# A change to a kernel

A Trainium2 kernel in raw Bass. Each change is traced through the code before it is run; then its result is given, and at the end why.

## The inputs

From the reference program:

~~~python
kernel_name = 'mk_adaln_ffn_d2_seqx_r4_0d8ace'
~~~

The reference program's inputs, by name, type and shape:

~~~text
x: float32 [128, 64, 1024]
itok_B_0_15: int32 [128]
itok_B_6_15: int32 [128]
L0_cond_weights: float32 [16, 64, 64]
L0_ffn_W_base: float32 [1024, 1024]
L0_ffn_b_base: float32 [1024]
L0_ffn_W_router: float32 [8, 1024]
L0_ffn_A: float32 [8, 16, 1024]
L0_ffn_B: float32 [8, 1024, 16]
L1_cond_base_weight: float32 [1024, 1024]
L1_cond_base_bias: float32 [1024]
L1_cond_lora_A_w: float32 [32, 16, 1024]
L1_cond_lora_B_w: float32 [32, 1024, 16]
L1_ffn_weight: float32 [1024, 1024]
L1_ffn_bias: float32 [1024]
L1_ffn_input_scale: float32 [1]
L1_ffn_weight_scale: float32 [1]
~~~

## The kernel

This version passes the check below. Parts that the changes do not touch are left out, as marked.

~~~python
from contextlib import ExitStack
import numpy as np
import concourse.bass as bass
from concourse import mybir
F32 = mybir.dt.float32
F32R = mybir.dt.float32r
BF16 = mybir.dt.bfloat16
U32 = mybir.dt.uint32
I32 = mybir.dt.int32
ALU = mybir.AluOpType
ACT = mybir.ActivationFunctionType
AXIS = mybir.AxisListType
P = 128
BATCH, CH, D = 128, 64, 1024
TILES = BATCH * CH // P
PER_TILE = P // CH
KC = D // P
HALF = 512
EXPERTS, RANK = 8, 16
ER = EXPERTS * RANK
LORA_SCALE = 2.0
LORAS = 32
LR = PER_TILE * RANK
G0_START = (0, 392, 776)
G0_WIDTH = (392, 384, 384)
G0_OUT = (ER + EXPERTS, 0, 0)
G0_COL = (0, 256, 640)
W0_COLS = ER + EXPERTS + D
G1_BASE = (320, 352, 352)
G1_COL = (0, 320, 672)
G1_AT = tuple(LR + c for c in G1_COL)
W1_COLS = LR + D
STACK = 3 * LR + 2
ROUND_C = 1.5 * 2.0 ** 20
MIN_NORMAL = 2.0 ** -6
OVERFLOW_C = float(np.float32(2.0 ** 127 / 235.0))
WQ_COLS = 256
WQ_PIECES = D * D // P // WQ_COLS
WQ_FIRST_TILE = 2
WQ_STEPS = 6
PREP_TILES = WQ_FIRST_TILE + WQ_PIECES
POOL_PIECES_A_TILE = 2
RING = 4
UNROLLED = -(-PREP_TILES // RING) * RING
def pairs_to(t):
    return (t + 1) // 2 + 1
def wq_piece(t):
    return t - WQ_FIRST_TILE if WQ_FIRST_TILE <= t < PREP_TILES else None
def build(nc, x, ids0, ids1, wc, m0, b0, b_base, w1t, base_bias, a1, b1, wf, bias2, s_in, s_w, out):
    x_t = x.rearrange("b c t -> (b c) t").rearrange("(n p) t -> n p t", p=P)
    out_t = out.rearrange("b c t -> (b c) t").rearrange("(n p) t -> n p t", p=P)
    x1_dram = nc.dram_tensor("x1_scratch", (TILES, P, D), F32, kind="Internal").ap()
    x1t_dram = nc.dram_tensor("x1t_scratch", (TILES, P, D), F32, kind="Internal").ap()
    a1_dram = nc.dram_tensor("a1_split", (LORAS, P, 2 * KC * RANK), F32, kind="Internal").ap()
    b1_dram = nc.dram_tensor("b1_split", (LORAS * RANK, 2, D), F32, kind="Internal").ap()
    bias_dram = nc.dram_tensor("bias_split", (2, D), F32, kind="Internal").ap()
    b1_ids = b1_dram.rearrange("(i r) s n -> i r s n", r=RANK)
    with ExitStack() as whole:
        def sb(name, shape, dt, stack=whole):
            return stack.enter_context(nc.sbuf_tensor(name, shape, dt))
        def sem(name):
            return whole.enter_context(nc.semaphore(name))
        bank_g = whole.enter_context(nc.psum_tensor("bank_g", [P, 3, 512], F32))
        bank_t = whole.enter_context(nc.psum_tensor("bank_t", [P, 512], F32))
        bank_y = whole.enter_context(nc.psum_tensor("bank_y", [P, 4, 512], F32))
        y_of = (bank_y[:, 2:4, :], bank_y[:, 0:2, :])
        bank_f, bank_l = bank_y[:, 0:2, :], bank_y[:, 2:4, :]
        w1h = sb("w1h", [P, KC * W1_COLS], F32R)
        w1l = sb("w1l", [P, KC * W1_COLS], F32R)
        w1h_k = w1h[:, :].rearrange("p (k n) -> p k n", k=KC)
        w1l_k = w1l[:, :].rearrange("p (k n) -> p k n", k=KC)
        wq = sb("wq", [P, KC, D], BF16)
        slot_mask = sb("slot_mask", [P, LR], F32)
        ids0_sb = sb("ids0_sb", [1, BATCH], I32)
        ids1_sb = sb("ids1_sb", [1, BATCH], I32)
        s_in_sb = sb("s_in_sb", [P, 1], F32)
        s_w_sb = sb("s_w_sb", [P, 1], F32)
        inv_in = sb("inv_in", [P, 1], F32)
        inv_w = sb("inv_w", [P, 1], F32)
        s_out = sb("s_out", [P, 1], F32)
        ones = sb("ones", [P, 1], F32)
        ring = sb("ring", [P, RING, D], F32)
        xbuf, x1buf = ring[:, 0:2, :], ring[:, 2:4, :]
        st_h = sb("st_h", [P, D], F32R)
        st_l = sb("st_l", [P, D], F32R)
        raw = sb("raw", [P, 2, HALF], F32)
        a_raw = raw[:, :, :].rearrange("p b (j c) -> p b j c", j=PER_TILE)
        s_ids = sem("s_ids")
        s_const = sem("s_const")
        mask_set = sem("mask_set")
        ones_set = sem("ones_set")
        s_scale = sem("s_scale")
        with ExitStack() as p1:
            w0h = sb("w0h", [P, KC, W0_COLS], F32R, p1)
            w0l = sb("w0l", [P, KC, W0_COLS], F32R, p1)
            b0h = sb("b0h", [P, D], F32R, p1)
            b0l = sb("b0l", [P, D], F32R, p1)
            x1_blocks = sb("x1_blocks", [P, D], F32, p1)
            wpair = sb("wpair", [P, RING, CH], F32, p1)
            b_base_sb = sb("b_base_sb", [P, D], F32, p1)
            hw = sb("hw", [P, ER], F32, p1)
            hw_parts = sb("hw_parts", [P, 2, ER], F32, p1)
            hwt = sb("hwt", [P, 2, P], F32R, p1)
            wq_val = sb("wq_val", [P, 2, WQ_COLS], F32, p1)
            wq_pow = sb("wq_pow", [P, WQ_COLS], F32, p1)
            wq_nan = wq_pow[:, :].bitcast(BF16)[:, 0:WQ_COLS]
            negmax = sb("negmax", [P, 1], F32, p1)
            esum = sb("esum", [P, 1], F32, p1)
            rsum = sb("rsum", [P, 1], F32, p1)
            top_sum = sb("top_sum", [P, 1], F32, p1)
            top_inv = sb("top_inv", [P, 1], F32, p1)
            expo = sb("expo", [P, EXPERTS], F32, p1)
            probs = sb("probs", [P, 2 * EXPERTS], F32, p1)
            sorted8 = sb("sorted8", [P, 8], F32, p1)
            to_replace = sb("to_replace", [P, 8], F32, p1)
            without_top = sb("without_top", [P, 2 * EXPERTS], F32, p1)
            top_probs = sb("top_probs", [P, EXPERTS], F32, p1)
            wq_raw = wq[:, :, :].rearrange("p k n -> p (k n)").bitcast(F32).rearrange("p (q n) -> p q n", n=HALF)
            stage = [wq_raw[:, q, :] for q in range(KC)]
            stage += [ring[:, RING - 1, q * HALF:(q + 1) * HALF] for q in range(2)]
            stage += [x1_blocks[:, q * HALF:(q + 1) * HALF] for q in range(2)]
            slots = len(stage)
            x_loaded = [sem(f"x_loaded{r}") for r in range(RING)]
            wc_loaded = [sem(f"wc_loaded{r}") for r in range(RING)]
            stage_loaded = [sem(f"stage_loaded{q}") for q in range(slots)]
            w0_hi = sem("w0_hi")
            w0_lo = sem("w0_lo")
            b_base_loaded = sem("b_base_loaded")
            y_ps = sem("y_ps")
            st_ps = [sem(f"st_ps{h}") for h in range(2)]
            st_used = [sem(f"st_used{h}") for h in range(2)]
            hi_done = [sem(f"hi_done{h}") for h in range(2)]
            lo_done = [sem(f"lo_done{h}") for h in range(2)]
            h_ps = sem("h_ps")
            negmax_done = sem("negmax_done")
            exp_done = sem("exp_done")
            rsum_done = sem("rsum_done")
            probs_done = sem("probs_done")
            sorted_done = sem("sorted_done")
            replace_done = sem("replace_done")
            top_sum_done = sem("top_sum_done")
            top_inv_done = sem("top_inv_done")
            without_done = sem("without_done")
            top_done = sem("top_done")
            hw_done = sem("hw_done")
            hw_turned = sem("hw_turned")
            hw_hi_done = sem("hw_hi_done")
            hw_lo_done = sem("hw_lo_done")
            hwt_done = [sem(f"hwt_done{e}") for e in range(2)]
            acc_ps = [sem(f"acc_ps{g}") for g in range(3)]
            xb_done = sem("xb_done")
            x1_done = [sem(f"x1_done{g}") for g in range(3)]
            blocks_done = sem("blocks_done")
            blocks_stored = sem("blocks_stored")
            x1_stored = sem("x1_stored")
            pool_loaded = [sem(f"pool_loaded{b}") for b in range(2)]
            pool_hi = sem("pool_hi")
            pool_lo = sem("pool_lo")
            split_stored = sem("split_stored")
            wq_loaded = [sem(f"wq_loaded{b}") for b in range(2)]
            wq_scaled = sem("wq_scaled")
            wq_step = sem("wq_step")
            w0_units = [("w", g, k) for g in range(2) for k in range(KC)]
            w0_units += [("b", h, 0) for h in range(2)]
            w0_units += [("w", 2, k) for k in range(KC)]
            w0_need = (KC, 2 * KC, len(w0_units))
            def w0_places(unit):
                kind, g, k = unit
                if kind == "b":
                    cols = slice(g * HALF, (g + 1) * HALF)
                    return b0[:, cols], HALF, b0h[:, cols], b0l[:, cols]
                cols = slice(G0_START[g], G0_START[g] + G0_WIDTH[g])
                return m0[k * P:(k + 1) * P, cols], G0_WIDTH[g], w0h[:, k, cols], w0l[:, k, cols]
            pool_units = [("A", u, 0) for u in range(LORAS // 4)]
            pool_units += [("B", r, h) for r in range(LORAS * RANK // P) for h in range(2)]
            pool_units += [("C", 0, 0)]
            tables = len(pool_units)
            pool_units += [("W", k, g) for k in range(KC) for g in range(3)]
            def pool_places(n):
                kind, u, v = pool_units[n]
                if kind == "A":
                    src = a1[4 * u:4 * u + 4].rearrange("i p c -> p i c")
                    to = [a1_dram[4 * u:4 * u + 4, :, s * P:(s + 1) * P].rearrange("i p c -> p i c") for s in range(2)]
                elif kind == "B":
                    src = b1[u * P:(u + 1) * P, v * HALF:(v + 1) * HALF]
                    to = [b1_dram[u * P:(u + 1) * P, s, v * HALF:(v + 1) * HALF] for s in range(2)]
                elif kind == "C":
                    src = base_bias.rearrange("(p c) -> p c", p=P)
                    to = [bias_dram[s].rearrange("(p c) -> p c", p=P) for s in range(2)]
                    cols = slice(n * HALF, n * HALF + D // P)
                    return src, D // P, w1h[:, cols], w1l[:, cols], to
                else:
                    cols = slice(G1_AT[v], G1_AT[v] + G1_BASE[v])
                    src = w1t[u * P:(u + 1) * P, G1_COL[v]:G1_COL[v] + G1_BASE[v]]
                    return src, G1_BASE[v], w1h_k[:, u, cols], w1l_k[:, u, cols], None
                cols = slice(n * HALF, (n + 1) * HALF)
                return src, HALF, w1h[:, cols], w1l[:, cols], to
            def pool_pieces(t):
                return range(POOL_PIECES_A_TILE * t, min(POOL_PIECES_A_TILE * (t + 1), len(pool_units)))
            def wq_place(u):
                per = D // WQ_COLS
                return u // per, slice(u % per * WQ_COLS, (u % per + 1) * WQ_COLS)
        with ExitStack() as p2:
            obuf = sb("obuf", [P, 2, D], F32, p2)
            b_stack = [sb(f"b_stack{b}", [STACK, D], F32R, p2) for b in range(2)]
            h_masked = sb("h_masked", [P, LR], F32, p2)
            h_parts = sb("h_parts", [P, 2, LR], F32, p2)
            ht = sb("ht", [STACK, P], F32R, p2)
            val = sb("val", [P, D], F32, p2)
            power = sb("power", [P, D], F32, p2)
            rounded = sb("rounded", [P, D], BF16, p2)
            nan_or_0 = sb("nan_or_0", [P, D], BF16, p2)
            rq = sb("rq", [P, D], BF16, p2)
            rqt = sb("rqt", [P, D], BF16, p2)
            bias2_sb = sb("bias2_sb", [P, D], F32, p2)
            x1_loaded = [sem(f"x1_loaded{b}") for b in range(2)]
            a_loaded = [sem(f"a_loaded{b}") for b in range(2)]
            b_loaded = [sem(f"b_loaded{b}") for b in range(2)]
            slot_done = sem("slot_done")
            bias2_loaded = sem("bias2_loaded")
            bias_rows = sem("bias_rows")
            h1_ps = sem("h1_ps")
            turned_loaded = [sem(f"turned_loaded{b}") for b in range(2)]
            masked_done = sem("masked_done")
            h_hi_done = sem("h_hi_done")
            ht_ones = sem("ht_ones")
            h_turned = sem("h_turned")
            h_lo_done = sem("h_lo_done")
            ht_done = [sem(f"ht_done{e}") for e in range(2)]
            r_ps = [sem(f"r_ps{g}") for g in range(3)]
            val_done = [sem(f"val_done{g}") for g in range(3)]
            power_done = sem("power_done")
            scaled_done = sem("scaled_done")
            shifted_done = sem("shifted_done")
            rounded_done = sem("rounded_done")
            nan_done = sem("nan_done")
            rq_done = sem("rq_done")
            rqt_in = sem("rqt_in")
            rqt_last_in = [sem(f"rqt_last_in{n}") for n in range(2)]
# ... lines 240 to 243 left out
            def turned(operand, h):
                return operand[:, h * HALF:(h + 1) * HALF].rearrange("p (k a j) -> p k a j", k=KC // 2, a=4)
            def in_blocks(tile, h):
                ordered = tile.rearrange("p (a k j) -> p k a j", a=4, k=KC)
                return ordered[:, h * KC // 2:(h + 1) * KC // 2]
            moves = [[(a, q) for a in part for q in range(4)] for part in ((0,), (1, 2, 3))]
            def move_hw(engine_move, share):
                for a, q in moves[share]:
                    last = engine_move(hwt[32 * q:32 * q + 32, :, 32 * a:32 * a + 32],
                                       hw_parts[32 * a:32 * a + 32, :, 32 * q:32 * q + 32])
                last.then_inc(hwt_done[share], 1)
            def move_h(engine_move, share):
                for a in sorted({a for a, _ in moves[share]}):
                    for s, part in enumerate((0, 1, 0)):
                        last = engine_move(ht[LR * s:LR * (s + 1), 32 * a:32 * a + 32],
                                           h_parts[32 * a:32 * a + 32, part, :])
                last.then_inc(ht_done[share], 1)
            last_parts = (range(0, G1_COL[2] // P), range(G1_COL[2] // P, KC))
            rqt_last = xbuf[:, 0, 0:D // 2].bitcast(BF16)
        with nc.Block() as block:
            @block.sync
            def _(sp):
# ... lines 266 to 268 left out
                def load_cond(t, r):
                    for j in range(PER_TILE):
                        which = sp.value_load(ids0_sb[0:1, bass.ds(PER_TILE * t + j, 1)], min_val=0, max_val=15)
                        rows = slice(j * CH, (j + 1) * CH)
                        sp.dma_start(wpair[rows, r, :],
                                     wc[bass.ds(which, 1)].rearrange("a c d -> (a c) d")).then_inc(wc_loaded[r], 16)
# ... lines 275 to 292 left out
                def load_pool_piece(n):
                    src, width, _, _, _ = pool_places(n)
                    sp.dma_start(raw[:, n % 2, 0:width], src).then_inc(pool_loaded[n % 2], 16)
                def load_wq_piece(u):
                    k, cols = wq_place(u)
                    sp.dma_start(wq_val[:, u % 2, :], wf[k * P:(k + 1) * P, cols])\
                      .then_inc(wq_loaded[u % 2], 16)
# ... lines 300 to 302 left out
                def feed(t):
                    for n in pool_pieces(t):
                        feed_pool(n)
                    feed_wq(wq_piece(t - 1))
                def feed_pool(n):
                    if n is not None:
                        sp.wait_ge(pool_lo, n + 1)
                        kind = pool_units[n][0]
                        _, _, hi, lo, to = pool_places(n)
                        if to:
                            for dram, part in zip(to, (hi.bitcast(F32), lo.bitcast(F32))):
                                if kind == "A":
                                    part = part.rearrange("p (i c) -> p i c", i=4)
                                sp.dma_start(dram, part).then_inc(split_stored, 16)
                        if n + 2 < len(pool_units):
                            load_pool_piece(n + 2)
                def feed_wq(u):
                    if u is not None and u + 2 < WQ_PIECES:
                        sp.wait_ge(wq_step, WQ_STEPS * (u + 1))
                        load_wq_piece(u + 2)
                def tile(t, r, more):
                    sp.wait_ge(x1_done[2], t + 1)
                    sp.dma_start(x1_dram[bass.ds(t, 1)].rearrange("a p n -> (a p) n"),
                                 ring[:, r, :]).then_inc(x1_stored, 16)
                    sp.wait_ge(blocks_done, t + 1)
                    to = x1t_dram[bass.ds(t, 1)].rearrange("o (q i) (a m) -> a (o i) q m", i=32, a=4)
                    for a in range(4):
                        sp.dma_start(to[a], x1_blocks[32 * a:32 * a + 32, :].rearrange("i (q m) -> i q m", q=4))\
                          .then_inc(blocks_stored, 16)
                    if more:
                        sp.wait_ge(x1_stored, 16 * (t + 1))
                        sp.dma_start(ring[:, r, :], x_t[bass.ds(t + RING, 1)].rearrange("a p n -> (a p) n"))\
                          .then_inc(x_loaded[r], 16)
                        load_cond(t + RING, r)
                for t in range(UNROLLED):
                    tile(t, t % RING, True)
                    feed(t)
                with sp.Fori(UNROLLED, TILES - 2 * RING + 1, RING) as i:
                    for r in range(RING):
                        tile(i + r, r, True)
                tile(TILES - 4, 0, False)
                tile(TILES - 3, 1, False)
                def load_turned(t, b):
                    sp.dma_start(xbuf[:, b, :], x1t_dram[bass.ds(t, 1)].rearrange("a p n -> (a p) n"))\
                      .then_inc(turned_loaded[b], 16)
                def load_x1(t, b):
                    sp.dma_start(x1buf[:, b, :], x1_dram[bass.ds(t, 1)].rearrange("a p n -> (a p) n"))\
                      .then_inc(x1_loaded[b], 16)
                def adapter(row, j):
                    return sp.value_load(ids1_sb[0:1, bass.ds(PER_TILE * row + j, 1)], min_val=0, max_val=LORAS - 1)
                def load_a(which, b, j):
                    sp.dma_start(a_raw[:, b, j, :], a1_dram[bass.ds(which, 1)].rearrange("a p c -> (a p) c"))\
                      .then_inc(a_loaded[b], 16)
                def load_b(which, b, j):
                    for s, part in enumerate((0, 0, 1)):
                        row = s * LR + j * RANK
                        sp.dma_start(b_stack[b][row:row + RANK, :].bitcast(F32),
                                     b1_ids[bass.ds(which, 1), :, part, :].rearrange("a r n -> (a r) n"))\
                          .then_inc(b_loaded[b], 16)
                sp.wait_ge(s_ids, 32)
                sp.wait_ge(split_stored, 32 * tables)
                sp.wait_ge(pool_lo, len(pool_units))
                for t in range(2):
                    for j in range(PER_TILE):
                        load_a(adapter(t, j), t, j)
                tile(TILES - 2, 2, False)
                sp.wait_ge(x1_stored, 16 * (TILES - 1))
                sp.wait_ge(blocks_stored, 64 * (TILES - 1))
                load_turned(0, 0)
                load_x1(0, 0)
                tile(TILES - 1, 3, False)
                for b in range(2):
                    sp.dma_start(b_stack[b][3 * LR:STACK, :].bitcast(F32), bias_dram).then_inc(bias_rows, 16)
                load_turned(1, 1)
                for j in range(PER_TILE):
                    load_b(adapter(0, j), 0, j)
                sp.wait_ge(x1_stored, 16 * TILES)
                sp.wait_ge(blocks_stored, 64 * TILES)
                sp.dma_start(bias2_sb[:, :], bias2.partition_broadcast(P)).then_inc(bias2_loaded, 16)
                load_x1(1, 1)
                def store_out(t, b):
                    sp.wait_ge(out_done[1], t + 1)
                    sp.dma_start(out_t[bass.ds(t, 1)].rearrange("a p n -> (a p) n"), obuf[:, b, :])\
                      .then_inc(out_stored[b], 16)
                def turn_rq(to, ks):
                    cols = slice(ks.start * P, ks.stop * P)
                    return sp.dma_start_transpose(to[:, cols].rearrange("p (k n) -> p k n", n=P), rq[:, cols])
                def tile(t, b, first, lag, more):
                    if more >= 1:
                        if not first:
                            sp.wait_ge(r_ps[2], t)
                            sp.wait_ge(slot_done, t)
                        for j in range(PER_TILE):
                            which = adapter(t + 1, j)
                            if not first:
                                load_a(which, 1 - b, j)
                            load_b(which, 1 - b, j)
                    if not first:
                        sp.wait_ge(s_const, 32)
                        sp.wait_ge(rq_done, t)
                        turn_rq(rqt, range(KC)).then_inc(rqt_in, 16)
                    if lag:
                        store_out(t - 2, b)
                    if more == 2:
                        sp.wait_ge(lo_done[1], TILES + t + 1)
                        sp.wait_ge(x1b_done, t + 1)
                        load_turned(t + 2, b)
                        load_x1(t + 2, b)
                tile(0, 0, True, False, 2)
                tile(1, 1, False, False, 2)
                with sp.Fori(2, TILES - 3, 2) as i:
                    tile(i, 0, False, True, 2)
                    tile(i + 1, 1, False, True, 2)
                tile(TILES - 2, 0, False, True, 1)
                tile(TILES - 1, 1, False, True, 0)
                for n, ks in enumerate(last_parts):
                    sp.wait_ge(rq_done, TILES + n)
                    turn_rq(rqt_last, ks).then_inc(rqt_last_in[n], 16)
                store_out(TILES - 2, 0)
                store_out(TILES - 1, 1)
                for b in range(2):
                    sp.wait_ge(out_stored[b], 16 * TILES // 2)
            @block.gpsimd
            def _(pool):
                pool.memset(ones[:, :], 1.0).then_inc(ones_set, 1)
                pool.wait_ge(b_base_loaded, 16)
                def add_bias(pairs, r):
                    pool.wait_ge(y_ps, pairs)
                    pool.tensor_tensor(ring[:, r, :], ring[:, r, :], b_base_sb[:, :], ALU.add).then_inc(xb_done, 1)
                def split(n):
                    _, width, hi, lo, _ = pool_places(n)
                    piece = raw[:, n % 2, 0:width]
                    pool.wait_ge(pool_loaded[n % 2], 16 * (n // 2 + 1))
                    if n == tables:
                        pool.wait_ge(split_stored, 32 * tables)
                    pool.tensor_scalar(hi, piece, 1.0, None, ALU.mult).then_inc(pool_hi, 1)
                    pool.wait_ge(pool_hi, n + 1)
                    pool.tensor_tensor(lo, piece, hi, ALU.subtract).then_inc(pool_lo, 1)
                for t in range(UNROLLED):
                    add_bias(pairs_to(t), t % RING)
                    for n in pool_pieces(t):
                        split(n)
                with pool.Fori(UNROLLED, TILES - RING + 1, RING) as i:
                    half = pool.snap(i // 2)
                    for r in range(RING):
                        add_bias(half + pairs_to(r), r)
                one = ones[:, :].unsqueeze(2)
                def fill_slot(t, b, loads):
                    pool.wait_ge(a_loaded[b], 32 * loads)
                    if not (isinstance(t, int) and t == 0):
                        pool.wait_ge(h1_ps, t)
                    for s, w in enumerate((w1h_k, w1l_k)):
                        to = w[:, :, 0:LR].rearrange("p k (j r) -> p j k r", j=PER_TILE)
                        for j in range(PER_TILE):
                            part = a_raw[:, b, j, s * P:(s + 1) * P].rearrange("p (k r) -> p k r", r=RANK)
                            last = pool.tensor_tensor(to[:, j], part, one.to_broadcast([P, KC, RANK]), ALU.mult)
                    last.then_inc(slot_done, 1)
                pool.wait_ge(ones_set, 1)
                fill_slot(0, 0, 1)
                def tile(t, b, x1_loads, a_loads, stored):
                    if a_loads is not None:
                        fill_slot(t + 1, 1 - b, a_loads)
                    if stored is None:
                        pool.wait_ge(x1_done[2], TILES)
                        pool.wait_ge(bias2_loaded, 16)
                    pool.wait_ge(x1_loaded[b], 16 * x1_loads)
                    if stored is not None:
                        pool.wait_ge(out_stored[b], stored)
                    pool.tensor_tensor(obuf[:, b, :], x1buf[:, b, :], bias2_sb[:, :], ALU.add).then_inc(x1b_done, 1)
                tile(0, 0, 1, 1, None)
                tile(1, 1, 1, 2, None)
                with pool.Fori(2, TILES - 3, 2) as i:
                    half = pool.snap(i // 2)
                    tile(i, 0, half + 1, half + 1, 8 * i)
                    tile(i + 1, 1, half + 1, half + 2, 8 * i)
                tile(TILES - 2, 0, TILES // 2, TILES // 2, 8 * (TILES - 2))
                tile(TILES - 1, 1, TILES // 2, None, 8 * (TILES - 2))
            @block.scalar
            def _(act):
                def copy(to, source):
                    return act.activation(to, source, ACT.Copy)
                def st_hi(t, used):
                    for h in range(2):
                        act.wait_ge(st_ps[h], t + 1)
                        if used is not None:
                            act.wait_ge(st_used[h], used)
                        act.activation(st_h[:, h * HALF:(h + 1) * HALF], bank_t[:, :], ACT.Copy)\
                           .then_inc(hi_done[h], 1)
                for n, unit in enumerate(w0_units):
                    _, width, hi, _ = w0_places(unit)
                    act.wait_ge(stage_loaded[n % slots], 16 * (n // slots + 1))
                    act.activation(hi, stage[n % slots][:, 0:width], ACT.Copy,
                                   scale=LORA_SCALE if unit[0] == "b" else 1.0).then_inc(w0_hi, 1)
                    if n == 1:
                        st_hi(0, None)
                def tile(t, more):
                    act.wait_ge(negmax_done, t + 1)
                    act.activation(expo[:, :], bank_g[:, 0, ER:ER + EXPERTS], ACT.Exp, bias=negmax[:, :],
                                   accum_out=esum[:, :]).then_inc(exp_done, 1)
                    act.wait_ge(hw_lo_done, t + 1)
                    move_hw(copy, 0)
                    if more:
                        st_hi(t + 1, t + 1)
                def scale_weight(u):
                    act.wait_ge(wq_loaded[u % 2], 16 * (u // 2 + 1))
                    val = wq_val[:, u % 2, :]
                    act.activation(val, val, ACT.Copy, scale=inv_w[:, :]).then_inc(wq_scaled, 1)
                for t in range(PREP_TILES):
                    tile(t, True)
                    if t == WQ_FIRST_TILE:
                        act.wait_ge(s_scale, 3)
                    if wq_piece(t) is not None:
                        scale_weight(wq_piece(t))
                with act.Fori(PREP_TILES, TILES - 3, 2) as i:
                    tile(i, True)
                    tile(i + 1, True)
                tile(TILES - 2, True)
                tile(TILES - 1, False)
                def turned_hi(t, b, loads):
                    act.wait_ge(turned_loaded[b], 16 * loads)
                    for h in range(2):
                        act.wait_ge(st_used[h], TILES + t)
                        act.activation(turned(st_h[:, :], h), in_blocks(xbuf[:, b, :], h), ACT.Copy)\
                           .then_inc(hi_done[h], 1)
                turned_hi(0, 0, 1)
                def tile(t, b, lag, loads):
                    act.wait_ge(h_lo_done, t + 1)
                    move_h(copy, 0)
                    if loads is not None:
                        turned_hi(t + 1, 1 - b, loads)
                    if lag:
                        act.wait_ge(rounded_done, t)
                    for g in range(3):
                        act.wait_ge(r_ps[g], t + 1)
                        at = LR if g == 0 else 0
                        act.activation(val[:, G1_COL[g]:G1_COL[g] + G1_BASE[g]],
                                       bank_g[:, g, at:at + G1_BASE[g]], ACT.Copy, scale=inv_in[:, :])\
                           .then_inc(val_done[g], 1)
                tile(0, 0, False, 1)
                tile(1, 1, True, 2)
                with act.Fori(2, TILES - 3, 2) as i:
                    half = act.snap(i // 2)
                    tile(i, 0, True, half + 1)
                    tile(i + 1, 1, True, half + 2)
                tile(TILES - 2, 0, True, TILES // 2)
                tile(TILES - 1, 1, True, None)
            @block.vector
            def _(dve):
                dve.memset(probs[:, :], -1.0).then_inc(probs_done, 1)
                dve.memset(to_replace[:, :], -1.0).then_inc(replace_done, 1)
                dve.memset(slot_mask[:, :], 0.0).then_inc(mask_set, 1)
                dve.wait_ge(mask_set, 1)
                for j in range(PER_TILE):
                    dve.memset(slot_mask[j * CH:(j + 1) * CH, j * RANK:(j + 1) * RANK], 1.0).then_inc(mask_set, 1)
                def turn_y(t, r, pairs, h):
                    if h == 0:
                        dve.wait_ge(y_ps, pairs)
                        if not (isinstance(t, int) and t == 0):
                            dve.wait_ge(lo_done[1], t)
                    else:
                        dve.wait_ge(lo_done[0], t + 1)
                    blocks = y_of[r % 2].rearrange("p j (s k i) -> p k (j s) i", s=2, k=KC)
                    ks = slice(h * KC // 2, (h + 1) * KC // 2)
                    dve.transpose(bank_t[:, :].rearrange("p (k g i) -> p k g i", k=KC // 2, g=4),
                                  blocks[:, ks]).then_inc(st_ps[h], 1)
                def st_lo(t, h):
                    half = slice(h * HALF, (h + 1) * HALF)
                    dve.wait_ge(hi_done[h], t + 1)
                    dve.tensor_tensor(st_l[:, half], bank_t[:, :], st_h[:, half], ALU.subtract)\
                       .then_inc(lo_done[h], 1)
                for n, unit in enumerate(w0_units):
                    _, width, hi, lo = w0_places(unit)
                    dve.wait_ge(w0_hi, n + 1)
                    piece = stage[n % slots][:, 0:width]
                    if unit[0] == "b":
                        dve.scalar_tensor_tensor(lo, piece, LORA_SCALE, hi, ALU.mult, ALU.subtract).then_inc(w0_lo, 1)
                    else:
                        dve.tensor_tensor(lo, piece, hi, ALU.subtract).then_inc(w0_lo, 1)
                    if n == 1:
                        for h in range(2):
                            turn_y(0, 0, pairs_to(0), h)
                            st_lo(0, h)
                dve.wait_ge(s_const, 32)
                dve.reciprocal(inv_in[:, :], s_in_sb[:, :]).then_inc(s_scale, 1)
                dve.reciprocal(inv_w[:, :], s_w_sb[:, :]).then_inc(s_scale, 1)
                dve.tensor_tensor(s_out[:, :], s_in_sb[:, :], s_w_sb[:, :], ALU.mult).then_inc(s_scale, 1)
                dve.wait_ge(s_scale, 3)
                def turned_lo(t, b, h):
                    dve.wait_ge(hi_done[h], TILES + t + 1)
                    dve.tensor_tensor(turned(st_l[:, :], h), in_blocks(xbuf[:, b, :], h),
                                      turned(st_h[:, :], h), ALU.subtract).then_inc(lo_done[h], 1)
                def quantize_weight(u):
                    val = wq_val[:, u % 2, :]
                    power = wq_pow[:, :]
                    k, cols = wq_place(u)
                    to = wq[:, k, cols]
                    base = WQ_STEPS * u
                    dve.wait_ge(wq_scaled, u + 1)
                    dve.tensor_scalar(power.bitcast(U32), val.bitcast(U32), 0x7F800000, None, ALU.bitwise_and)\
                       .then_inc(wq_step, 1)
                    dve.wait_ge(wq_step, base + 1)
                    dve.tensor_scalar(power, power, MIN_NORMAL, ROUND_C, ALU.max, ALU.mult).then_inc(wq_step, 1)
                    dve.wait_ge(wq_step, base + 2)
                    dve.tensor_tensor(val, val, power, ALU.add).then_inc(wq_step, 1)
                    dve.wait_ge(wq_step, base + 3)
                    dve.tensor_tensor(to, val, power, ALU.subtract).then_inc(wq_step, 1)
                    dve.wait_ge(wq_step, base + 4)
                    dve.tensor_scalar(wq_nan, to, OVERFLOW_C, 0.0, ALU.mult, ALU.mult).then_inc(wq_step, 1)
                    dve.wait_ge(wq_step, base + 5)
                    dve.tensor_tensor(to, to, wq_nan, ALU.add).then_inc(wq_step, 1)
                def tile(t, r, next_pairs, blocks, more, piece=None):
                    n = t + 1
                    dve.wait_ge(h_ps, n)
                    dve.tensor_reduce(negmax[:, :], bank_g[:, 0, ER:ER + EXPERTS], AXIS.X, ALU.max, negate=True)\
                       .then_inc(negmax_done, 1)
                    dve.wait_ge(exp_done, n)
                    dve.reciprocal(rsum[:, :], esum[:, :]).then_inc(rsum_done, 1)
                    dve.max(sorted8[:, :], expo[:, :]).then_inc(sorted_done, 1)
                    dve.wait_ge(rsum_done, n)
                    dve.tensor_scalar(probs[:, 0:EXPERTS], expo[:, :], rsum[:, :], None, ALU.mult)\
                       .then_inc(probs_done, 1)
                    dve.wait_ge(sorted_done, n)
                    dve.tensor_scalar(to_replace[:, 0:2], sorted8[:, 0:2], rsum[:, :], None, ALU.mult)\
                       .then_inc(replace_done, 1)
                    dve.wait_ge(probs_done, n + 1)
                    dve.wait_ge(replace_done, n + 1)
                    dve.tensor_tensor(top_sum[:, :], to_replace[:, 0:1], to_replace[:, 1:2], ALU.add)\
                       .then_inc(top_sum_done, 1)
                    dve.match_replace(without_top[:, :], to_replace[:, :], probs[:, :], 0.0)\
                       .then_inc(without_done, 1)
                    dve.wait_ge(top_sum_done, n)
                    dve.reciprocal(top_inv[:, :], top_sum[:, :]).then_inc(top_inv_done, 1)
                    dve.wait_ge(without_done, n)
                    dve.tensor_tensor(top_probs[:, :], probs[:, 0:EXPERTS], without_top[:, 0:EXPERTS],
                                      ALU.subtract).then_inc(top_done, 1)
                    dve.wait_ge(top_done, n)
                    dve.wait_ge(top_inv_done, n)
                    gate = top_probs[:, :].unsqueeze(2).to_broadcast([P, EXPERTS, RANK])
                    dve.scalar_tensor_tensor(hw[:, :].rearrange("p (e r) -> p e r", r=RANK),
                                             bank_g[:, 0, 0:ER].rearrange("p (e r) -> p e r", r=RANK),
                                             top_inv[:, :], gate, ALU.mult, ALU.mult).then_inc(hw_done, 1)
                    hi, lo = hw_parts[:, 0, :], hw_parts[:, 1, :]
                    dve.wait_ge(hw_done, n)
                    dve.transpose(lo, hw[:, :]).then_inc(hw_turned, 1)
                    dve.wait_ge(hw_turned, n)
                    dve.tensor_copy(hi.bitcast(F32R), lo).then_inc(hw_hi_done, 1)
                    dve.wait_ge(hw_hi_done, n)
                    dve.tensor_tensor(lo, lo, hi, ALU.subtract).then_inc(hw_lo_done, 1)
                    dve.wait_ge(hw_lo_done, n)
                    move_hw(dve.tensor_copy, 1)
                    if more:
                        turn_y(n, r + 1, next_pairs, 0)
                        st_lo(n, 0)
                        turn_y(n, r + 1, next_pairs, 1)
                    else:
                        turned_lo(0, 0, 0)
                    dve.wait_ge(xb_done, n)
                    for g in range(3):
                        dve.wait_ge(acc_ps[g], n)
                        width = G0_WIDTH[g] - G0_OUT[g]
                        cols = slice(G0_COL[g], G0_COL[g] + width)
                        dve.tensor_tensor(ring[:, r, cols], bank_g[:, g, G0_OUT[g]:G0_WIDTH[g]],
                                          ring[:, r, cols], ALU.add).then_inc(x1_done[g], 1)
                        if g == 0 and more:
                            st_lo(n, 1)
                        elif g == 0:
                            turned_lo(0, 0, 1)
                    dve.wait_ge(x1_done[2], n)
                    if blocks is not None:
                        dve.wait_ge(blocks_stored, blocks)
                    dve.transpose(x1_blocks[:, :].rearrange("p (q k j) -> p k q j", q=4, k=KC),
                                  ring[:, r, :].rearrange("p (k q j) -> p k q j", q=4, k=KC)).then_inc(blocks_done, 1)
                    if piece is not None:
                        quantize_weight(piece)
                for t in range(UNROLLED):
                    tile(t, t % RING, pairs_to(t + 1), 64 * t if t else None, True, wq_piece(t))
                with dve.Fori(UNROLLED, TILES - 2 * RING + 1, RING) as i:
                    half = dve.snap(i // 2)
                    for r in range(RING):
                        tile(i + r, r, half + pairs_to(r + 1), 64 * (i + r), True)
                for t in range(TILES - RING, TILES):
                    tile(t, t % RING, pairs_to(t + 1), 64 * t, t < TILES - 1)
                def quantize(n, tiles, turned, freed, cols=slice(0, D), g=2):
                    v, w = val[:, cols], power[:, cols]
                    dve.wait_ge(val_done[g], tiles)
                    dve.tensor_scalar(w.bitcast(U32), v.bitcast(U32), 0x7F800000, None,
                                      ALU.bitwise_and).then_inc(power_done, 1)
                    dve.wait_ge(power_done, n)
                    dve.tensor_scalar(w, w, MIN_NORMAL, ROUND_C, ALU.max, ALU.mult).then_inc(scaled_done, 1)
                    dve.wait_ge(scaled_done, n)
                    dve.tensor_tensor(v, v, w, ALU.add).then_inc(shifted_done, 1)
                    dve.wait_ge(shifted_done, n)
                    dve.tensor_tensor(rounded[:, cols], v, w, ALU.subtract).then_inc(rounded_done, 1)
                    dve.wait_ge(rounded_done, n)
                    dve.tensor_scalar(nan_or_0[:, cols], rounded[:, cols], OVERFLOW_C, 0.0, ALU.mult, ALU.mult)\
                       .then_inc(nan_done, 1)
                    dve.wait_ge(nan_done, n)
                    if turned is not None:
                        dve.wait_ge(rqt_in, 16 * turned)
                    if freed is not None:
                        dve.wait_ge(f_ps[1], freed)
                    dve.tensor_tensor(rq[:, cols], rounded[:, cols], nan_or_0[:, cols], ALU.add)\
                       .then_inc(rq_done, 1)
                def finish(t, b, bank=bank_f):
                    dve.wait_ge(x1b_done, t + 1)
                    for h in range(2):
                        half = slice(h * HALF, (h + 1) * HALF)
                        dve.wait_ge(f_ps[h], t + 1)
                        dve.scalar_tensor_tensor(obuf[:, b, half], bank[:, h, :], s_out[:, :],
                                                 obuf[:, b, half], ALU.mult, ALU.add).then_inc(out_done[h], 1)
                def stack_h(t):
                    n = t + 1
                    dve.wait_ge(h1_ps, n)
                    dve.tensor_tensor(h_masked[:, :], bank_g[:, 0, 0:LR], slot_mask[:, :], ALU.mult)\
# ... lines 717 to 726 left out
                def tile(t, b, lag, more):
                    if lag >= 1:
                        quantize(t, t, *((t - 1, t - 1) if lag >= 2 else (None, None)))
                    stack_h(t)
                    if lag >= 2:
                        finish(t - 2, b)
                    if more:
                        for h in range(2):
                            turned_lo(t + 1, 1 - b, h)
# ... lines 736 to 738 left out
                tile(1, 1, 1, True)
                with dve.Fori(2, TILES - 3, 2) as i:
                    tile(i, 0, 2, True)
                    tile(i + 1, 1, 2, True)
# ... lines 743 to 749 left out
            def _(pe):
                def cond_in(pair, turned):
                    for r, loads in pair:
                        pe.wait_ge(x_loaded[r], 16 * loads)
                        pe.wait_ge(wc_loaded[r], 32 * loads)
                    if turned is not None:
                        pe.wait_ge(st_ps[1], turned)
                def cond(pair):
                    for r, _ in pair:
                        for s in range(2):
                            cols = slice(s * D // 4, (s + 1) * D // 4)
                            for q in range(4):
                                for j in range(PER_TILE):
                                    rows = slice(j * CH, (j + 1) * CH)
                                    last = pe.matmul(y_of[r % 2][32 * q:32 * q + 32, j, cols],
                                                     wpair[rows, r, 32 * s:32 * s + 32],
                                                     ring[rows, r, q * D // 4:(q + 1) * D // 4],
                                                     start=True, stop=True)
                    last.then_inc(y_ps, 1)
# ... lines 769 to 785 left out
                def tile(t, prior, pair):
                    n = t + 1
                    pe.wait_ge(lo_done[0], n)
                    for g in range(3):
                        if prior:
                            pe.wait_ge(x1_done[g], t)
                        last = bank(g, n, prior, pair if g == 1 else ())
                        if g == 0:
                            last.then_inc(h_ps, 1)
                        if g == 1 and pair:
                            cond(pair)
                    for e in range(2):
                        pe.wait_ge(hwt_done[e], n)
                    for g in range(3):
                        to = bank_g[:, g, G0_OUT[g]:G0_WIDTH[g]]
                        cols = slice(G0_COL[g], G0_COL[g] + G0_WIDTH[g] - G0_OUT[g])
                        pe.matmul(to, hwt[:, 0, :], b0h[:, cols], start=False, stop=False, skip_group_check=True)
                        pe.matmul(to, hwt[:, 0, :], b0l[:, cols], start=False, stop=False, skip_group_check=True)
                        pe.matmul(to, hwt[:, 1, :], b0h[:, cols], start=False, stop=True, skip_group_check=True)\
                          .then_inc(acc_ps[g], 1)
# ... lines 806 to 810 left out
                tile(3, True, ())
                with pe.Fori(RING, TILES - 2 * RING + 1, RING) as i:
                    loads = pe.snap(i // RING)
                    tile(i, True, [(1, loads + 1), (2, loads + 1)])
# ... lines 815 to 834 left out
                def ffn(t):
                    pe.wait_ge(rqt_in, 16 * (t + 1))
                    for h in range(2):
                        for k in range(KC):
                            last = pe.matmul(bank_f[:, h, :], rqt[:, k * P:(k + 1) * P],
                                             wq[:, k, h * HALF:(h + 1) * HALF], start=(k == 0), stop=(k == KC - 1))
                        last.then_inc(f_ps[h], 1)
                def last_ffn():
                    for n, ks in enumerate(last_parts):
                        pe.wait_ge(rqt_last_in[n], 16)
                        for h in range(2):
                            for k in ks:
                                last = pe.matmul(bank_l[:, h, :], rqt_last[:, k * P:(k + 1) * P],
                                                 wq[:, k, h * HALF:(h + 1) * HALF],
                                                 start=(k == 0), stop=(k == KC - 1))
                            if n == 1:
                                last.then_inc(f_ps[h], 1)
                def main(t, g, lag):
                    if lag:
                        pe.wait_ge(val_done[g], t)
                    else:
                        pe.wait_ge(x1_done[g], TILES)
                    last = bank(g, t + 1)
                    if g == 0:
                        last.then_inc(h1_ps, 1)
                def stacks_in(t, b, loads):
                    pe.wait_ge(b_loaded[b], 96 * loads)
                    for e in range(2):
                        pe.wait_ge(ht_done[e], t + 1)
                def add_lora(g, b):
                    at = LR if g == 0 else 0
                    pe.matmul(bank_g[:, g, at:at + G1_BASE[g]], ht[:, :],
                              b_stack[b][:, G1_COL[g]:G1_COL[g] + G1_BASE[g]],
                              start=False, stop=True, skip_group_check=True).then_inc(r_ps[g], 1)
                def operands_in(t):
                    pe.wait_ge(lo_done[0], TILES + t + 1)
                    pe.wait_ge(slot_done, t + 1)
                def tile(t, b, loads, lag):
                    operands_in(t)
                    for g in range(3):
                        main(t, g, lag)
                    if not lag:
                        pe.wait_ge(bias_rows, 32)
                        pe.wait_ge(ht_ones, 1)
                    stacks_in(t, b, loads)
                    for g in range(3):
                        add_lora(g, b)
                    if lag == 2:
                        pe.wait_ge(out_done[1], t - 1)
                    if lag:
                        ffn(t - 1)
                tile(0, 0, 1, 0)
                tile(1, 1, 1, 1)
                with pe.Fori(2, TILES - 3, 2) as i:
                    half = pe.snap(i // 2)
                    tile(i, 0, half + 1, 2)
# ... lines 891 to 903 left out
def kernel(x, itok_B_0_15, itok_B_6_15, L0_cond_weights, L0_ffn_W_base, L0_ffn_b_base, L0_ffn_W_router,
           L0_ffn_A, L0_ffn_B, L1_cond_base_weight, L1_cond_base_bias, L1_cond_lora_A_w, L1_cond_lora_B_w,
           L1_ffn_weight, L1_ffn_bias, L1_ffn_input_scale, L1_ffn_weight_scale):
    import concourse.bacc as bacc
    from concourse.bass_utils import run_bass_kernel_spmd
    def lay(a):
        return np.ascontiguousarray(a)
# ... lines 911 to 931 left out
    args = {n: nc.dram_tensor(n, a.shape, mybir.dt.from_np(a.dtype), kind="ExternalInput").ap()
            for n, a in arrays.items()}
    out = nc.dram_tensor("out", (BATCH, CH, D), F32, kind="ExternalOutput").ap()
# ... lines 935 to 938 left out
~~~

## The check

Each version is built for the chip and then run in the instruction-level simulator with its race detector on. The run must end, and the outputs must be finite and agree with the reference within bounds. A version can fail by a data race, a semaphore race, a deadlock, NaN or inf, wrong values, a read of memory that it has not written, or a refusal by the build. The simulator fills memory that was never written with NaN and refuses most reads of bytes that still belong to an earlier tile.

## Change 1, to the kernel above

~~~diff
--- before.py
+++ after.py
@@ -36,7 +36,7 @@
 OVERFLOW_C = float(np.float32(2.0 ** 127 / 235.0))
 WQ_COLS = 256
 WQ_PIECES = D * D // P // WQ_COLS
-WQ_FIRST_TILE = 2
+WQ_FIRST_TILE = 21
 WQ_STEPS = 6
 PREP_TILES = WQ_FIRST_TILE + WQ_PIECES
 POOL_PIECES_A_TILE = 2
~~~

### Trace

1. The diff has one hunk: `WQ_FIRST_TILE` goes from 2 to 21. It feeds `PREP_TILES`, `UNROLLED` and `wq_piece`, and with these the loop bounds on sp, pool, act and dve, the timing of `wq_val`, `wq_pow`, `wq`, and the semaphores `wq_loaded`, `wq_scaled`, `wq_step`. No shape or buffer size changes.

2. Numbers. `TILES` = 128*64/128 = 64. `WQ_PIECES` = 1024*1024/128/256 = 32. `PREP_TILES` goes from 34 to 53. `UNROLLED` = ceil(53/4)*4 = 56; before it was 36. `wq_piece(t)` is t-21 for t = 21..52.

3. Weight stream. On act, `for t in range(PREP_TILES)` scales piece 0 at tile 21 and piece 31 at tile 52. On dve, `tile(t, ..., wq_piece(t))` over `range(56)` quantizes the same pieces at the same tiles. On sp, `feed_wq(wq_piece(t - 1))` at t = 22 waits for `wq_step` 6 and loads piece 2; at t = 51 it handles u = 29 and loads piece 31. All 32 pieces are covered. The first two loads sit in left-out lines (partly left out), and they write `wq_val`, which has no other user. Closed.

4. Does the later start hurt `wq` as a staging area? `stage` is read only by the w0 unit loops, which stand ahead of every dve tile, and the first `wq` write is now later. Closed.

5. Pool pieces. `pool_units` holds 8 + 8 + 1 + 24 = 41 entries, two a tile, so the last falls at t = 20. `range(56)` on both sp and pool covers them; later ranges are empty. The counts toward `pool_lo` and `split_stored` are the same.

6. sp tile coverage. Static 0..55, then `sp.Fori(UNROLLED, TILES - 2 * RING + 1, RING)` is Fori(56, 57, 4): one trip, tiles 56..59, loading 60..63. Then 60, 61, 62, 63 without loads. Complete.

7. dve tile coverage. Static 0..55, Fori(56, 57, 4) gives 56..59, and `range(TILES - RING, TILES)` gives 60..63. For i = 56, half = 28 and `half + pairs_to(1)` = 30, while `pairs_to(57)` = 30. Complete.

8. pool coverage. Fori(56, 61, 4) has i = 56 and 60, so tiles 56..63; `half + pairs_to(0)` = 29 = `pairs_to(56)`. Complete. The printed PE loop starts at `RING`, untouched by the constant.

9. act coverage. After static 0..52 comes `act.Fori(PREP_TILES, TILES - 3, 2)`, now Fori(53, 61, 2). The bound is exclusive: with 34 the trips were 34, 36, ..., 60, covering 34..61, which joins `tile(TILES - 2, True)` at 62. With 53 the trips are 53, 55, 57, 59, each doing i and i + 1: tiles 53..60. The next call is tile 62. Is tile 61 done anywhere else on act? No printed line does it. The start has turned odd while the tail expects an even one.

10. Follow it. After act's tile 60, `exp_done` stands at 61, and `st_hi(61, 61)` has produced `hi_done` 62. PE can therefore form tile 61's gate logits, and dve's tile 61 runs `tensor_reduce`, raising `negmax_done` to 62. dve then waits at `dve.wait_ge(exp_done, n)` with n = 62.

11. act goes into tile(62, True), whose first line is `act.wait_ge(negmax_done, t + 1)`, which needs 63. Only dve's tile 62 gives the 63rd increment, and dve stands in tile 61 waiting for the 62nd `exp_done`, which only act gives. The cycle closes on every schedule. sp then waits on `x1_done[2]` for tile 61 as well.

12. Could a race be met before that? Up to tile 60 each engine performs matching per-tile sequences with unchanged waits. act's scaling still waits on `s_scale` 3 at t = 21 before the first use of `inv_w`. `wq_val` reuse is ordered by `wq_step` to sp and `wq_loaded` back to act. No new unordered pair appears.

13. Weighing: the weight schedule, pool stream and four-tile loops hold. The two-tile act loop loses tile 61, a certain fault. The forecast is a mutual wait between act (`negmax_done` 63) and dve (`exp_done` 62), so the run never ends.

Verdict before the run: it deadlocks (chance of passing: 2 in 100).

### Result

The version deadlocked.

~~~text
DeadlockException: Deadlock detected!
simulate(): machine quiescent with 16 timeline(s) still parked — deadlock:
  core 0 I-10030: parked on SemWait { wait: SyncWait { sync_type: semaphore, id: 152, ant_name: Some("hwt_done0"), wait_mode: sem_ge_imm, wait_value: Some(62), wait_reg: None }, receive_overhead_ns: 12 }
  core 0 I-2628: parked on SemWait { wait: SyncWait { sync_type: semaphore, id: 160, ant_name: Some("x1_done2"), wait_mode: sem_ge_imm, wait_value: Some(62), wait_reg: None }, receive_overhead_ns: 0 }
  core 0 I-3385: parked on SemWait { wait: SyncWait { sync_type: semaphore, id: 128, ant_name: Some("y_ps"), wait_mode: sem_ge_reg, wait_value: None, wait_reg: Some("Pool_tmp_3382") }, receive_overhead_ns: 35 }
  core 0 I-4321: parked on SemWait { wait: SyncWait { sync_type: semaphore, id: 138, ant_name: Some("negmax_done"), wait_mode: sem_ge_imm, wait_value: Some(63), wait_reg: None }, receive_overhead_ns: 8 }
  core 0 I-8464: parked on SemWait { wait: SyncWait { sync_type: semaphore, id: 139, ant_name: Some("exp_done"), wait_mode: sem_ge_imm, wait_value: Some(62), wait_reg: None }, receive_overhead_ns: 7 }
[cut]
~~~

## Trying a fix

Steps 9 to 11 name it: act, lacking tile 61, is parked on `negmax_done` 63, dve on `exp_done` 62; `hwt_done0` 62 is act's missing share. The listing is cut. act's unrolled part must end on an even tile; `UNROLLED` (56) does, keeping `WQ_FIRST_TILE` 21.

~~~diff
--- before.py
+++ after.py
@@ -508,5 +508,5 @@
                     val = wq_val[:, u % 2, :]
                     act.activation(val, val, ACT.Copy, scale=inv_w[:, :]).then_inc(wq_scaled, 1)
-                for t in range(PREP_TILES):
+                for t in range(UNROLLED):
                     tile(t, True)
                     if t == WQ_FIRST_TILE:
@@ -514,5 +514,5 @@
                     if wq_piece(t) is not None:
                         scale_weight(wq_piece(t))
-                with act.Fori(PREP_TILES, TILES - 3, 2) as i:
+                with act.Fori(UNROLLED, TILES - 3, 2) as i:
                     tile(i, True)
                     tile(i + 1, True)
~~~

Static tiles 0 to 55 and trips at 56, 58 and 60 bring act through tile 61, joining the call for 62. `wq_piece` returns None at 53 to 55, so `scale_weight` still runs 32 times and every semaphore count keeps its total. The second phase, which the first run never reached, is the remaining risk; its buffers are first written after the last tiles, well behind tile 52's final weight piece. A pass is expected. Chance of passing: 94 in 100.

The patched version passed the check.

The run confirms the patch on a complete simulated pass; it was not run on a chip. It cures the fault: tile 61 is issued once, no wait is added, and no part of the change or overlap is given up. The hunks were run only together. "must end on an even tile" is wrong: the unrolled part ends at tile 55, and a separate call for tile 61 would also serve. "first written after the last tiles" fails for `raw`, which `load_a` refills before `tile(TILES - 2, 2, False)`.

## Why change 1 failed

The deciding rule is the code's loop arithmetic: a loop of step 2 that does `i` and `i + 1` meets a tail at tile 62 only from an even start. Before the change, `PREP_TILES` was 34 and supplied it. The waits are the kernel's own, so a chip would hang too (not run); the Trainium skill's page on debugging hangs names unsatisfiable waits as a cause.

The trace in hindsight. The forecast was right. Step 9 decided it, and steps 10 and 11 named both waits of the cycle and the one on sp. The parked waits on `y_ps` and `hwt_done0` were not named: the second needs act's share of `move_hw` for tile 61, and the first likely follows from the same stall. Step 3 leaned on left-out lines for the first two weight loads. The patched version ran to its end with no race reported, which agrees with step 12.

To carry over. When a constant that sets where a stepped hardware loop starts is changed, list the indices covered by the unrolled part, the loop and the tail on every engine, and check that the start still has the parity or multiple that the fixed tail expects.
